# A change to a kernel

A Trainium2 kernel in raw Bass. Each change is traced through the code before it is run; then its result is given, and at the end why.

## The inputs

From the reference program:

~~~python
kernel_name = 'mk_gnn_preln_d2_gnn_r8_fe1c5e'
~~~

The reference program's inputs, by name, type and shape:

~~~text
x: float32 [6250, 128]
src: int32 [206250]
dst: int32 [206250]
edge_attr_128: float32 [206250, 128]
L0_gnn_W: float32 [128, 128]
L0_gnn_b: float32 [128]
L0_gnn_gamma: float32 [128]
L0_gnn_beta: float32 [128]
L1_gnn_u: float32 [64, 128]
L1_gnn_W1: float32 [384, 128]
L1_gnn_b1: float32 [128]
L1_gnn_W2: float32 [128, 128]
L1_gnn_b2: float32 [128]
L1_gnn_W3: float32 [128, 128]
L1_gnn_b3: float32 [128]
~~~

## The kernel

This version passes the check below. Parts that the changes do not touch are left out, as marked.

~~~python
import math
from contextlib import ExitStack
import concourse.bass as bass
from concourse import mybir
F32 = mybir.dt.float32
BF16 = mybir.dt.bfloat16
F16 = mybir.dt.float16
I32 = mybir.dt.int32
I16 = mybir.dt.int16
ALU = mybir.AluOpType
ACT = mybir.ActivationFunctionType
AX = mybir.AxisListType
P = 128
GT = 5
GE = GT * P
CG = 4
CT = CG * GT
W = 32
WT = 6
CP = CT * WT
WC = 96
R = 3
WN = 3
TS = 80
SPARES = 16
# ... lines 26 to 28 left out
def gnn_kernel(nc, x, src, dst, edge_attr, w_gcn, b_gcn, gamma, beta, u, w1, b1, w2, b2, w3, b3, out):
    N, D = x.shape
# ... lines 31 to 37 left out
    S = -(-E // (R * CT * P))
    STEPS = S
    GB = S * CG
# ... lines 41 to 43 left out
    AW = N + WC
# ... lines 45 to 63 left out
    with ExitStack() as ctx:
        def sb(name, shape, dt=F32, scope=ctx):
            return scope.enter_context(nc.sbuf_tensor(name, shape, dt))
        def bank(name, shape, scope):
            return scope.enter_context(nc.psum_tensor(name, shape, F32))
# ... lines 69 to 79 left out
        acc = sb("acc", [P, 2, AW])
        rel = sb("rel", [P, R, GT, GB], I16)
# ... lines 82 to 85 left out
        slot_now = sb("slot_now", [P, R, S])
# ... lines 87 to 91 left out
        iota_c = sb("iota_c", [P, WC])
# ... lines 93 to 127 left out
        before = sb("before", [P, GC + 1])
# ... lines 129 to 191 left out
        def gather_spares(pool, bounded, spare_in):
            pool.wait_ge(bounded, 1)
            pool.indirect_dma_start(spare_raw[:], None, src_elements,
                                    bass.IndirectOffsetOnAxis(ap=spare_int[:], axis=0)).then_inc(spare_in, 16)
        def turn_bases(pe, ps_base, bounded, based):
            pe.wait_ge(bounded, 1)
            pe.transpose(ps_base[0:1, 0:SPARES], spare[:, WN + 1:WN + 2], ident[0:SPARES, 0:SPARES]).then_inc(based, 1)
# ... lines 199 to 208 left out
        def turn_spares(pe, ps_keys, ps_lows, keyed, turned_back):
            pe.wait_ge(keyed, 1)
            pe.transpose(ps_keys[:, 0:SPARES], spare_keys[:], ident[0:SPARES, 0:SPARES])
            pe.transpose(ps_lows[:, 0:SPARES], spare_lows[:], ident[0:SPARES, 0:SPARES]).then_inc(turned_back, 1)
# ... lines 213 to 231 left out
        hot_ready, counted, low_made, placed_deg, deg_step = (
            sem(f"deg_{n}", degree) for n in "hot counted low_made placed step".split())
        BATCHES = CC // DB
        def make_hot(v, b):
# ... lines 236 to 239 left out
            v.tensor_tensor(hot[b % HOTS][:], offsets.unsqueeze(2).to_broadcast(whole),
                            iota_deg[:].unsqueeze(1).to_broadcast(whole), ALU.is_equal).then_inc(hot_ready, 1)
# ... lines 242 to 276 left out
        with ExitStack() as scope:
# ... lines 278 to 295 left out
            in_chunk = sb("in_chunk", [GB, CG], scope=scope)
            of_chunk = sb("of_chunk", [GB, S], scope=scope)
            by_slot = sb("by_slot", [GB, R, CG, W], scope=scope)
            by_count = sb("by_count", [GB, R, WT, CG, GT], scope=scope)
# ... lines 300 to 304 left out
            turn = [bank(f"turn{k}", [P, 8, P], scope) for k in range(2)]
            ps_turn = [turn[k][:, 0:BC, :].rearrange("p b f -> p (b f)") for k in range(2)]
            ps_lin = [turn[k][:, BC:2 * BC, :].rearrange("p b f -> p (b f)") for k in range(2)]
            ps_rows_t = bank("ps_rows_t", [P, 8, P], scope)
            low_rows = ps_rows_t[0:1, 0:BC, :].rearrange("a b f -> a (b f)")[:, 0:R * GB]
            high_rows = ps_rows_t[0:1, BC:2 * BC, :].rearrange("a b f -> a (b f)")[:, 0:R * GB]
            ps_x = bank("ps_x", [P, 512], scope)
            ps_y = bank("ps_y", [P, 512], scope)
# ... lines 313 to 325 left out
            assert BATCHES == 9
# ... lines 327 to 329 left out
            assert FB % X_PARTS == 0
            x_in = [sem(f"x_in{k}", scope) for k in range(X_PARTS + 1)]
            with nc.Block() as block:
                @block.sync
                def _(sp):
# ... lines 335 to 344 left out
                    for k, vec in enumerate((b_gcn, gamma, beta, b1, b2)):
# ... lines 346 to 348 left out
                    sp.dma_start(xs[0:TAILN, FB, :], x[FB * P:N, :]).then_inc(x_in[X_PARTS], 16)
# ... lines 350 to 362 left out
                def _(pool):
# ... lines 364 to 372 left out
                    for first, fill in ((last, NOWHERE), (last + OVER, 0.0), (last + GE, NOWHERE)):
                        ins = pool.affine_select(out=pen[:], in_=pen[:], compare_op=ALU.is_ge, fill=fill,
                                                 base=first - 1, pattern=[[-1, GE]], channel_multiplier=-GE)
                        link(ins)
                    pool.sem_inc(pen_ok, 1)
                    for target, pattern, base in (
                            (iota_c, [[1, WC]], 0), (iota_w, [[1, W]], 0), (iota_deg, [[1, WT], [0, CT]], 0),
                            (slot_row, [[0, CG], [1, W]], 0), (deg_row, [[1, WT], [0, CT]], 0)):
# ... lines 381 to 386 left out
                    for r in range(R):
                        whole = [GB, CG, W]
                        pool.tensor_tensor(by_slot[:, r], in_chunk[:].unsqueeze(2).to_broadcast(whole),
                                           lim[:, r:r + 1].unsqueeze(2).to_broadcast(whole), ALU.mult)
                    for r in range(R):
                        whole = [GB, WT, CG, GT]
                        ins = pool.tensor_tensor(by_count[:, r].rearrange("p n c t -> p n (c t)")
                                                 .rearrange("p n (c t) -> p n c t", t=GT),
                                                 in_chunk[:].unsqueeze(1).unsqueeze(3).to_broadcast(whole),
                                                 tile_min[:, r, :].unsqueeze(1).unsqueeze(1).to_broadcast(whole), ALU.mult)
# ... lines 397 to 422 left out
                    pool.memset(acc[:, 1, :], 0.0)
                    pool.wait_ge(consts, CONSTS)
                @block.vector
                def _(v):
# ... lines 427 to 430 left out
                    v.tensor_reduce(in_chunk[:], ident[0:GB, 0:GB].rearrange("p (n g) -> p g n", g=CG), AX.X, ALU.add)
                    v.tensor_reduce(of_chunk[:], ident[0:GB, 0:GB].rearrange("p (n g) -> p n g", g=CG), AX.X,
                                    ALU.add).then_inc(chosen, 1)
                    v.wait_ge(counting, 1)
                    v.tensor_copy(iota_node[:], count_row[0:CP, 0:P].unsqueeze(2).to_broadcast([CP, P, S]))
                    link(v.tensor_copy(iota_key[:], count_row[:].unsqueeze(2).to_broadcast([P, KEYS, 2])))
# ... lines 437 to 440 left out
                    v.tensor_reduce(tile_min[:], edge_f[:].rearrange("g r (t e) -> g r t e", t=GT), AX.X, ALU.min)
                    link(v.tensor_reduce(tile_max[:], raw_d[:].rearrange("g r (t e) -> g r t e", t=GT), AX.X, ALU.max))
# ... lines 443 to 450 left out
                    v.scalar_tensor_tensor(out=lim[:, 2 * R:], in0=widest[:, 0:1], scalar=float(W),
                                           in1=widest[:, 1:2], op0=ALU.mult, op1=ALU.max).then_inc(lims, 1)
                    for r in range(R):
                        v.tensor_tensor(drow[:, r, :].rearrange("g (t e) -> g t e", t=GT),
                                        edge_f[:, r, :].rearrange("g (t e) -> g t e", t=GT),
                                        tile_min[:, r, :].unsqueeze(2).to_broadcast([GB, GT, P]), ALU.subtract)\
# ... lines 457 to 474 left out
                    v.tensor_reduce(chunk_row[:, 0, :], low_rows.rearrange("a (c g) -> a c g", g=CG), AX.X, ALU.min)\
                     .then_inc(chunks_ok, 1)
                    v.tensor_reduce(chunk_row[:, 1, :], high_rows.rearrange("a (c g) -> a c g", g=CG), AX.X, ALU.max)
# ... lines 478 to 505 left out
                    def bn_part(c):
                        v.wait_ge(lin_saved, c + 1)
                        return v.bn_stats(bstats[:, c, :], h_t[:, c * NC:min(N, (c + 1) * NC)])
# ... lines 509 to 545 left out
                def _(act):
                    def save_turn(k):
                        act.wait_ge(turned, k + 1)
                        if k < R:
                            act.copy(drel[:, k * GB:(k + 1) * GB].rearrange("p g t -> p t g"), turn[k % 2][:, 0:GT, 0:GB])\
                               .then_inc(turn_read, 1)
                        else:
                            act.copy(rel[:, k - R], turn[k % 2][:, 0:GT, 0:GB]).then_inc(turn_read, 1)
# ... lines 554 to 564 left out
                    for c in range(CHUNKS + 1):
# ... lines 566 to 571 left out
                        if c >= 1:
                            k = c - 1
                            act.wait_ge(lin_ready, k + 1)
                            act.activation(h_t[:, k * NC:min(N, (k + 1) * NC)],
                                           ps_lin[k % 2][:, 0:min(N, (k + 1) * NC) - k * NC], ACT.Identity,
# ... lines 577 to 580 left out
                def _(pe):
                    def turn_rows(k):
# ... lines 583 to 586 left out
                        for t in range(GT):
                            ins = pe.transpose(turn[k % 2][:, t, 0:GB], rows.rearrange(order, t=GT)[:, t, :],
# ... lines 589 to 653 left out
        span = nc.values_load(span_int[0:1, 0:1], min_val=0, max_val=N * W)
        chunk_span = nc.values_load(span_int[0:1, 1:2], min_val=0, max_val=N)
        degree_passes = nc.snap(span // (W * WT) + 1)
        chunk_passes = nc.snap(chunk_span // WC + 1)
        with ExitStack() as scope:
            ps_tally = bank("ps_tally", [P, 512], scope)
            ps_degree = bank("ps_degree", [P, 512], scope)
            with nc.If(degree_passes > 1):
                with nc.Fori(1, degree_passes):
# ... lines 663 to 669 left out
                    with nc.Block() as block:
# ... lines 671 to 684 left out
                        def _(pe):
                            for b in range(BATCHES):
                                pe.wait_ge(hot_ready, b + 1)
                                with pe.Fori(0, DB) as c:
                                    pe.matmul(ps_tally[0:CP, bass.ds(c + b * DB, 1)],
                                              hot[b % HOTS][:, bass.ds(c, 1)].rearrange("p c n t -> p (c n t)"),
                                              ones_col[:], start=True, stop=True).then_inc(counted, 1)
                            for r in range(R):
# ... lines 693 to 696 left out
                                with pe.Fori(int(r == 0), S - int(r == R - 1)) as c:
                                    pe.matmul(ps_degree[:, 0:NB],
                                              low_hot[r][:, :, bass.ds(c, 1)].rearrange("p n c -> p (n c)"),
                                              block_hot[:, r, :, bass.ds(c, 1)].rearrange("p n c -> p (n c)"),
# ... lines 701 to 705 left out
        attr = sb("attr", [P, R * CG, GE])
# ... lines 707 to 712 left out
        x_again = attr[:].rearrange("p g e -> p (g e)")[:, 0:NB * P].rearrange("p (b f) -> p b f", f=P)
# ... lines 714 to 716 left out
        def load_attr(sp, a, groups):
            c, r = divmod(a, R)
            first = (r * GB + c * CG) * GE
            sp.dma_start(attr[:, r * CG:r * CG + groups, :],
                         edge_attr[first:first + groups * GE, :].rearrange("(g p t) f -> p g (t f)", p=P, t=GT))\
              .then_inc(attr_in[r], 16)
        KEY_BATCHES = -(-MC // KB)
        with ExitStack() as scope:
            scaled = sb("scaled", [P, CHUNKS, NC], scope=scope)
            spare_shift, spare_hot = (sb(n, [P, GC, SPARES], scope=scope) for n in ("spare_shift", "spare_hot"))
# ... lines 727 to 737 left out
            ps_rows = [bank(f"ps_rows{k}", [P, BC, P], scope) for k in range(ROWS)]
            ps_self = [bank(f"ps_self{k}", [P, NC], scope) for k in range(2)]
            ps_plan = bank("ps_plan", [P, 512], scope)
            ps_keys, ps_lows = (bank(n, [P, KB * P], scope) for n in ("ps_keys", "ps_lows"))
# ... lines 742 to 759 left out
            def held(b):
                return min(KB, MC - b * KB)
            with nc.Block() as block:
                @block.gpsimd
                def _(pool):
# ... lines 765 to 768 left out
                    def gather_sources(k):
# ... lines 770 to 772 left out
                        pool.indirect_dma_start(src_raw[:, k, :], None, src_elements,
                                                bass.IndirectOffsetOnAxis(ap=begin_int[:, k:k + 1], axis=0))\
# ... lines 775 to 783 left out
                    pool.memset(acc[:, 0, NB * P:], 0.0)
                @block.tensor
                def _(pe):
# ... lines 787 to 803 left out
                    def turn_keys(b):
# ... lines 805 to 809 left out
                        for k in range(held(b)):
# ... lines 811 to 854 left out
                def _(act):
# ... lines 856 to 870 left out
                    def save_low(b):
# ... lines 872 to 874 left out
                        act.copy(low_16[:, b % 2, 0:held(b), :], low_int[:, b % 2, 0:held(b), :]).then_inc(lows_ok, 1)
                    def save_keys(b):
                        n = min(held(b) * P, MAIN - b * KB * P)
                        part = slice(b * KB * P, b * KB * P + n)
                        act.wait_ge(keys_turned, b + 1)
                        act.copy(key[:, part], ps_keys[:, 0:n])
                        act.copy(src_lo[:, part], ps_lows[:, 0:n]).then_inc(keys_saved, 1)
# ... lines 882 to 898 left out
                def _(v):
# ... lines 900 to 906 left out
                    v.memset(h_t[:, N:], 0.0)
# ... lines 908 to 921 left out
                    link(v.tensor_tensor(begins[:], inner[:], plan_cum.unsqueeze(1).to_broadcast([P, WN + 1, GC]), ALU.add))
                    link(v.tensor_scalar(begins[:], begins[:], float(E), None, ALU.min))
                    v.tensor_copy(begin_int[:], begins[:, 0, :]).then_inc(begins_ok, 1)
                    link(v.tensor_tensor(sizes[:], begins[:, 1:, :],
                                         begins[:, 0, :].unsqueeze(1).to_broadcast([P, WN, GC]), ALU.subtract))
                    link(v.tensor_scalar(sizes_int[:, 0, :], sizes[:, WN - 1, :], float(P - 1), None, ALU.add))
                    v.tensor_scalar(sizes_16[:], sizes[:, :, 0:MC].unsqueeze(3).to_broadcast([P, WN, MC, 2]), FAR, None,
# ... lines 929 to 933 left out
                    def mark(n):
                        whole = [P, MC, P // 2, 2]
                        return v.tensor_tensor(passed[:, n].rearrange("p k (r b) -> p k r b", b=2),
                                               iota_edge.rearrange("p (r b) -> p r b", b=2).unsqueeze(1).to_broadcast(whole),
                                               sizes_16[:, n].unsqueeze(2).to_broadcast(whole), ALU.is_ge)
                    def count_spares():
                        v.wait_ge(before_ready, 1)
                        link(v.tensor_copy(before[:], plan_before))
                        link(v.tensor_scalar(span_row[:, 2:3], before[0:1, GC:], -0.75, float(W * WT) / SPARES, ALU.add, ALU.mult))
                        link(v.tensor_tensor(span_row[:, 3:4], span_row[:, 2:3], span_row[:, 0:1], ALU.max))
                        v.tensor_copy(more_int[:], span_row[:, 3:4])
                    def split_sources(b):
                        n = held(b)
# ... lines 947 to 992 left out
                def _(sp):
                    for a in range(R):
                        load_attr(sp, a, CG)
                    sp.dma_start(w1_sb[:], w1.rearrange("(k p) n -> p k n", p=P)).then_inc(mlp_in, 16)
                    sp.dma_start(w2_sb[:], w2).then_inc(mlp_in, 16)
                    sp.dma_start(w3_sb[:], w3).then_inc(mlp_in, 16)
                    sp.dma_start(b3_rows[:], b3.rearrange("(a n) -> a n", a=1).to_broadcast([P, P])).then_inc(mlp_in, 16)
        more = nc.values_load(more_int[0:1, 0:1], min_val=0, max_val=N * W)
        passes = nc.snap(more // (W * WT) + 1)
        OCT = 8
        QUAD = 4
        OCTS = TS // OCT
# ... lines 1005 to 1024 stand in the diff
            return OCTS * s if s <= SHORT else OCTS * (s - 1) + SPARES // OCT
        def first_tile(s):
            return MAIN if s == SHORT else TS * (s - (s > SHORT))
        with ExitStack() as scope:
# ... lines 1029 to 1041 stand in the diff
                "last_in spare_added").split())
            (spares_chosen, spares_summed, spares_bounded, spares_based, spare_in, spares_keyed, spares_turned) = (
                sem(f"pass_{n}", scope) for n in (
                "spares_chosen spares_summed spares_bounded spares_based spare_in spares_keyed spares_turned").split())
            pass_scratch = [counts_sb[k][:].rearrange("p h s -> p (h s)")[:, 0:2 * GC * SPARES].bitcast(F32)
                            .rearrange("p (k j) -> p k j", j=SPARES) for k in range(2)]
            pass_bank = [ps_counts[k][:].rearrange("p a b -> p (a b)") for k in range(2)]
            with nc.Fori(0, passes) as slot_pass:
                with nc.If(slot_pass > 0):
                    with nc.Block() as block:
                        @block.sync
                        def _(sp):
                            for s in (summed, last_in, x_loaded, *attr_in):
                                sp.sem_clear(s)
                            for a in range(R):
                                load_attr(sp, a, CG)
                        @block.tensor
                        def _(pe):
                            for s in (hots, built, saved, taken, spares_chosen, spares_keyed):
# ... lines 1061 to 1066 left out
                        def _(pool):
                            pool.dma_reset()
                            for s in (attr_hots, sums_saved, place_hots, placed, added,
# ... lines 1070 to 1074 left out
                    with nc.Block() as block:
# ... lines 1076 to 1085 left out
                        def _(v):
                            link = chained(v, pass_step)
                            v.tensor_scalar(iota_w[:], iota_w[:], float(W), None, ALU.add)
                            v.memset(key[:, 0:MAIN], NOWHERE)
                            v.tensor_scalar(slot_node[:], slot_node[:], float(W), None, ALU.add)
                            link(v.tensor_scalar(before[:], before[:], -float(SPARES), None, ALU.add))
# ... lines 1092 to 1097 left out
                with nc.Fori(0, chunk_passes) as chunk_pass:
                    with nc.If(chunk_pass > 0):
                        with nc.Block() as block:
                            @block.sync
                            def _(sp):
                                for s in (summed, last_in, x_loaded, *attr_in):
                                    sp.sem_clear(s)
                                for a in range(R):
                                    load_attr(sp, a, CG)
                            @block.tensor
                            def _(pe):
                                for s in (hots, built, saved, taken):
# ... lines 1110 to 1114 left out
                            def _(pool):
                                pool.dma_reset()
                                for s in (attr_hots, sums_saved, place_hots, placed, added,
# ... lines 1118 to 1120 left out
                            def _(v):
# ... lines 1122 to 1124 left out
                                v.tensor_scalar(slot_now[:], slot_now[:], -float(WC), None, ALU.add)
                                link(v.tensor_scalar(starts[:], starts[:], float(WC), None, ALU.add))
                                v.tensor_scalar(starts_int[:], starts[:], float(N), None, ALU.min)
                    with nc.Block() as block:
                        @block.sync
                        def _(sp):
                            for a in range(R, CC):
                                c, r = divmod(a, R)
                                sp.wait_ge(summed, a - R + 1)
                                groups = min(CG, FULL - r * GB - c * CG)
                                for g in range(groups, CG):
                                    sp.dma_start(attr[:, r * CG + g, :], attr_last).then_inc(last_in, 16)
                                if groups < CG:
                                    sp.wait_ge(last_in, 16 * (CG - groups))
                                load_attr(sp, a, groups)
                            sp.wait_ge(summed, CC)
                            for c in range(CHUNKS - 1):
                                sp.dma_start(x_again[:, c * BC:(c + 1) * BC, :], x_full[:, c * BC:(c + 1) * BC, :])\
                                  .then_inc(x_loaded, 16)
                            sp.wait_ge(x_loaded, 16 * (CHUNKS - 1))
                        @block.gpsimd
# ... lines 1146 to 1154 stand in the diff
                            def save_quad(s, k):
                                n = quads_before(s) + k
                                act.wait_ge(built, n + 1)
                                if k == 0 and s >= 2:
                                    act.wait_ge(multiplied, s - 1)
                                act.copy(counts_sb[s % 2][:].rearrange("p h (n t) -> p h n t", n=WN)
# ... lines 1161 to 1190 stand in the diff
                            base_regs = [v.alloc_register(f"base{j}") for j in range(SPARE_ADDS)]
                            def make_oct(s, b):
                                n = octs_before(s) + b
                                if n >= 2:
                                    v.wait_ge(built, 2 * (n - 1))
                                first = first_tile(s) + b * OCT
                                tiles = slice(first, first + OCT)
                                whole = [P, OCT // 2, P, 2]
                                v.tensor_tensor(lo_hot[:, n % 2],
                                                src_lo[:, tiles].rearrange("p (b c) -> p b c", c=2).unsqueeze(2)
                                                .to_broadcast(whole),
                                                iota_lo[:].unsqueeze(1).to_broadcast(whole), ALU.is_equal)
                                whole = [P, OCT // 2, KEYS, 2]
                                v.tensor_tensor(key_hot[:, n % 2],
                                                key[:, tiles].rearrange("p (b c) -> p b c", c=2).unsqueeze(2)
                                                .to_broadcast(whole),
                                                iota_key[:].unsqueeze(1).to_broadcast(whole), ALU.is_equal)\
# ... lines 1208 to 1224 stand in the diff
                                    v.wait_ge(taken, s)
                                new = ps_product[s % 2][:, 0:SLOTS].rearrange("p (n t) -> p t n", n=WN)
                                mine = acc[:, 0, first_tile(s) * WN:(first_tile(s) + TS) * WN].rearrange("p (t n) -> p t n", n=WN)
                                v.scalar_tensor_tensor(out=mine, in0=new, scalar=UNSCALE, in1=mine, op0=ALU.mult, op1=ALU.add)\
                                 .then_inc(taken, 1)
                            def take_spares():
                                v.wait_ge(multiplied, SHORT + 1)
# ... lines 1232 to 1245 stand in the diff
                                for j in range(SPARE_ADDS):
                                    if first + j >= 1:
                                        v.wait_ge(spare_added, first + j)
                                    start = v.snap(base_regs[j], min_val=0, max_val=N)
                                    win = acc[:, 0, bass.ds(start, WN)]
                                    v.tensor_tensor(win, win, spare_sums[:, first + j, :], ALU.add)\
# ... lines 1252 to 1299 stand in the diff
                                quad, c = divmod(q, QUAD)
                                if c == 0 and not (first and quad < 2):
                                    pe.wait_ge(saved, quads + quad - 1)
                                if q % OCT == 0:
                                    pe.wait_ge(hots, octs + q // OCT + 1)
                                held, pair = q // OCT % 2, q % OCT // 2
                                ins = pe.matmul(ps_counts[quad % 2][:, c, 0:KEYS], lo_hot[:, held, pair, :, q % 2],
                                                key_hot[:, held, pair, :, q % 2], start=True, stop=True)
                                if c == QUAD - 1:
                                    ins.then_inc(built, 1)
                            def multiply(side, parts, tiles=TS):
                                product = ps_product[side][:, 0:tiles * WN].rearrange("p (n t) -> p n t", n=WN)
                                counts = counts_sb[side][:].rearrange("p h (n t) -> p h n t", n=WN)[:, :, :, 0:tiles]
                                for part in parts:
                                    h, low = divmod(part, 2)
                                    ins = pe.matmul(ps_product[side][:, 0:SLOTS] if tiles == TS else product, table_sb[:, h, low, :],
                                                    counts_sb[side][:, h, :] if tiles == TS else counts[:, h], start=(part == 0),
# ... lines 1317 to 1343 stand in the diff
                                quads, octs = ((quads_before(s), octs_before(s)) if like >= 5 else (s * QUADS, s * OCTS))
                                for q in range(TS):
# ... lines 1346 to 1352 stand in the diff
                                        if LAG <= q < LAG + QUICK:
                                            multiply(1 - side, QUICK_PART[q - LAG], SPARES)
                                    elif q >= LAG and not first:
# ... lines 1356 to 1395 stand in the diff
                            with pe.Fori(2, (STEPS - 1) // 2) as i:
                                step(i, 1, 3)
                                step(i, 0, 4)
# ... lines 1399 to 1407 stand in the diff
            def ring(name):
                return sb(name, [P, 2, NC], scope=scope)
            xs = x_again
            stats = sb("stats2", [P, NB, 6], scope=scope)
            mean, var, rstd, shift = (sb(n, [P, NB], scope=scope) for n in ("mean2", "var2", "rstd2", "shift2"))
            relu_ring, h2_ring, h2t_ring, z1_ring, z2_ring, y_ring, x3_ring = (
                ring(n) for n in ("relu_ring", "h2_ring", "h2t_ring", "z1_ring", "z2_ring", "y_ring", "x3_ring"))
            ps_turn, ps_h2, ps_3 = ([bank(f"ps_{n}{k}", [P, NC], scope) for k in range(2)] for n in ("t", "h", "three"))
            ps_1, ps_2 = (bank(f"ps_{n}", [P, NC], scope) for n in ("one", "two"))
            (zeroed, b1u_done, b1u_ok, conv_turned, relu_ready, x1_ready, dve_step, var_ok, root_ok, norm_ok, h2_ready,
# ... lines 1418 to 1433 left out
            with nc.Block() as block:
                @block.sync
                def _(sp):
                    sp.wait_ge(zeroed, 1)
                    sp.dma_start(xs[0:TAILN, FB, :], x[FB * P:N, :]).then_inc(tail_in, 16)
                    for c in range(CHUNKS):
# ... lines 1440 to 1443 left out
                        else:
                            sp.dma_start(out[FB * P:N, :], rows_of[0:TAILN, 0, :]).then_inc(y_out[c % 2], 16)
# ... lines 1446 to 1448 left out
                def _(pool):
                    pool.memset(xs[:, FB, :], 0.0).then_inc(zeroed, 1)
                    for s in SLOTS_ALL:
# ... lines 1452 to 1457 left out
                        if M3_AT <= s < CHUNKS + M3_AT:
# ... lines 1459 to 1464 left out
                            pool.tensor_tensor(slot(x3_ring, c).rearrange("p (b f) -> p b f", b=width(c)),
                                               xs[:, c * BC:c * BC + width(c), :],
                                               b3_rows[:].unsqueeze(1).to_broadcast([P, width(c), P]), ALU.add)\
# ... lines 1468 to 1573 left out
                def _(pe):
                    def turn_sums(c):
                        if c >= 2:
                            pe.wait_ge(relu_ready, c - 1)
                        for k in range(width(c)):
                            b = c * BC + k
                            ins = pe.transpose(ps_turn[c % 2][:, k * P:(k + 1) * P], acc[:, 0, b * P:(b + 1) * P], ident[:])
# ... lines 1581 to 1586 left out
                    for s in range(0, CHUNKS + M3_AT):
# ... lines 1588 to 1604 left out
                        if M1_AT <= s < CHUNKS + M1_AT:
# ... lines 1606 to 1609 left out
                            pe.matmul(ps_1[:, 0:n], w1_sb[:, 1, :], acc[:, 1, c * NC:c * NC + n], start=True, stop=False)
# ... lines 1611 to 1628 left out
def kernel(**inputs):
# ... lines 1630 to 1635 left out
    for name in _INS:
        a = _np.ascontiguousarray(inputs[name])
        arrays[f"in_{name}_dram"] = a
        args.append(nc.dram_tensor(f"in_{name}_dram", a.shape, _mybir.dt.from_np(a.dtype), kind="ExternalInput").ap())
    for i, (shape, dtype) in enumerate(_OUTS):
        dt = _mybir.dt.from_np(_np.dtype(dtype))
        args.append(nc.dram_tensor(f"out_{i}_dram", shape, dt, kind="ExternalOutput").ap())
# ... lines 1643 to 1646 left out
~~~

## The check

Each version is built for the chip and then run in the instruction-level simulator with its race detector on. The run must end, and the outputs must be finite and agree with the reference within bounds. A version can fail by a data race, a semaphore race, a deadlock, NaN or inf, wrong values, a read of memory that it has not written, or a refusal by the build. The simulator fills memory that was never written with NaN and refuses most reads of bytes that still belong to an earlier tile.

## Change 1, to the kernel above

~~~diff
--- before.py
+++ after.py
@@ -1005,20 +1005,17 @@
         QUADS = TS // QUAD
         LAG = 4
         SLOTS = TS * WN
-        WIN = SLOTS
         PART = [range(2 * NB * j // TS, 2 * NB * (j + 1) // TS) for j in range(TS)]
-        SUM_AT = {q: (j, tiles) for j, places in enumerate(((6, 15), (32, 41), (58, 67)))
-                  for q, tiles in zip(places, (range(0, 3), range(3, GT)))}
+        SUM_AT, SHORT_SUM_AT, LAST_SUM_AT = 24, 10, 56
+        PLACE_AT, SHORT_PLACE_AT, LAST_PLACE_AT = 40, 15, 72
         PARTS = 2 * NB
         SHORT = STEPS - 2
         SHORT_PART = [range(PARTS * j // (SPARES - LAG), PARTS * (j + 1) // (SPARES - LAG)) for j in range(SPARES - LAG)]
-        SHORT_SUM_AT = {1: (0, range(0, 3)), 2: (0, range(3, GT)), 5: (1, range(0, 3)), 6: (1, range(3, GT)),
-                        10: (2, range(0, 3)), 11: (2, range(3, GT))}
         QUICK = 40
         QUICK_PART = [range(PARTS * j // QUICK, PARTS * (j + 1) // QUICK) for j in range(QUICK)]
         SPARE_ADDS = 8
         PLACES = R * S
-        assert WIN >= SLOTS and WIN + 2 * WC <= 512 and TS % (2 * OCT) == 0 and SPARES == 2 * OCT == 2 * SPARE_ADDS
+        assert SLOTS <= 512 and R * WC <= 512 and R * P <= 512 and TS % (2 * OCT) == 0 and SPARES == 2 * OCT == 2 * SPARE_ADDS
         def quads_before(s):
             return QUADS * s if s <= SHORT else QUADS * (s - 1) + SPARES // QUAD
         def octs_before(s):
@@ -1029,13 +1026,14 @@
             counts_sb = [sb(f"counts_sb{k}", [P, NB, SLOTS], F16, scope) for k in range(2)]
             lo_hot = sb("lo_hot", [P, 2, OCT // 2, P, 2], BF16, scope)
             key_hot = sb("key_hot", [P, 2, OCT // 2, KEYS, 2], BF16, scope)
-            attr_hot = sb("attr_hot", [P, 2, GT, CG, W], scope=scope)
-            place_hot = sb("place_hot", [P, 2, WC], scope=scope)
-            sums_sb = sb("sums_sb", [P, P], scope=scope)
+            attr_hot = sb("attr_hot", [P, R, GT, CG, W], scope=scope)
+            place_hot = sb("place_hot", [P, R, WC], scope=scope)
+            sums_sb = sb("sums_sb", [P, R, P], scope=scope)
             spare_sums = sb("spare_sums", [P, SPARES, WN], scope=scope)
             ps_counts = [bank(f"ps_counts{k}", [P, QUAD, 256], scope) for k in range(2)]
             ps_product = [bank(f"ps_product{k}", [P, 512], scope) for k in range(2)]
             ps_sums = bank("ps_sums", [P, 512], scope)
+            ps_place = bank("ps_place", [P, 512], scope)
             (pass_step, hots, built, saved, multiplied, taken, attr_hots, summed, sums_saved, place_hots, placed, added,
              last_in, spare_added) = (sem(n, scope) for n in (
                 "pass_step hots built saved multiplied taken attr_hots summed sums_saved place_hots placed added "
@@ -1146,9 +1144,9 @@
                         def _(pool):
                             for n in range(PLACES):
                                 s, kind = divmod(n, R)
-                                if n >= 2:
-                                    pool.wait_ge(placed, n - 1)
-                                pool.tensor_scalar(place_hot[:, n % 2, :], iota_c[:], slot_now[:, kind, s:s + 1], None,
+                                if n >= R:
+                                    pool.wait_ge(placed, n - R + 1)
+                                pool.tensor_scalar(place_hot[:, n % R, :], iota_c[:], slot_now[:, kind, s:s + 1], None,
                                                    ALU.is_equal).then_inc(place_hots, 1)
                         @block.scalar
                         def _(act):
@@ -1161,30 +1159,17 @@
                                          [:, :, :, k * QUAD:(k + 1) * QUAD],
                                          ps_counts[n % 2][:, :, 0:KEYS].rearrange("p t (h n) -> p h n t", n=WN))\
                                    .then_inc(saved, 1)
-                            def save_sums(s, j):
-                                a = s * R + j
-                                act.wait_ge(summed, a + 1)
-                                if a >= 1:
-                                    act.wait_ge(placed, a)
-                                act.copy(sums_sb[:], ps_sums[:, 0:P]).then_inc(sums_saved, 1)
+                            def save_sums(s):
+                                act.wait_ge(summed, R * (s + 1))
+                                if s >= 1:
+                                    act.wait_ge(placed, R * s)
+                                act.copy(sums_sb[:].rearrange("p j f -> p (j f)"), ps_sums[:, 0:R * P]).then_inc(sums_saved, 1)
                             for s in range(STEPS):
-                                if s == SHORT:
-                                    save_quad(s, 0)
-                                    save_sums(s, 0)
-                                    save_quad(s, 1)
-                                    save_sums(s, 1)
-                                    save_quad(s, 2)
-                                    save_quad(s, 3)
-                                    save_sums(s, 2)
-                                    continue
-                                for k in range(QUADS):
+                                sum_at = SHORT_SUM_AT if s == SHORT else LAST_SUM_AT if s > SHORT else SUM_AT
+                                for k in range(SPARES // QUAD if s == SHORT else QUADS):
+                                    if k == sum_at // QUAD:
+                                        save_sums(s)
                                     save_quad(s, k)
-                                    if k == 5:
-                                        save_sums(s, 0)
-                                    if k == 11:
-                                        save_sums(s, 1)
-                                    if k == 17:
-                                        save_sums(s, 2)
                         @block.vector
                         def _(v):
                             regs = [[v.alloc_register(f"start{k}_{j}") for j in range(R)] for k in range(2)]
@@ -1208,17 +1193,15 @@
                                  .then_inc(hots, 1)
                             def make_attr_hot(a):
                                 s, r = divmod(a, R)
-                                if a >= 2:
-                                    v.wait_ge(summed, a - 1)
+                                if a >= R:
+                                    v.wait_ge(summed, a - R + 1)
                                 whole = [P, GT, CG, W]
-                                v.tensor_tensor(attr_hot[:, a % 2], rel[:, r, :, s * CG:(s + 1) * CG].unsqueeze(3)
+                                v.tensor_tensor(attr_hot[:, r], rel[:, r, :, s * CG:(s + 1) * CG].unsqueeze(3)
                                                 .to_broadcast(whole),
                                                 iota_w[:].unsqueeze(1).unsqueeze(1).to_broadcast(whole),
                                                 ALU.is_equal).then_inc(attr_hots, 1)
                             def take_product(s):
                                 v.wait_ge(multiplied, s + 1)
-                                v.wait_ge(added, min(PLACES - 1, 3 * s + 5))
-                                v.wait_ge(placed, min(PLACES, 3 * s + 6))
                                 if s > SHORT:
                                     v.wait_ge(spare_added, SPARES)
                                 if s >= 1:
@@ -1232,14 +1215,16 @@
                                 v.wait_ge(taken, SHORT)
                                 new = ps_product[SHORT % 2][:, 0:SPARES * WN].rearrange("p (n t) -> p t n", n=WN)
                                 v.tensor_scalar(spare_sums[:], new, UNSCALE, None, ALU.mult).then_inc(taken, 1)
-                            def add(n, s, kind, side, window):
-                                v.wait_ge(placed, n + 1)
-                                if n >= 1:
-                                    v.wait_ge(added, n)
-                                start = v.snap(regs[s % 2][kind], min_val=0, max_val=N)
-                                win = acc[:, 1, bass.ds(start, WC)]
-                                new = ps_product[side][:, WIN + window * WC:WIN + (window + 1) * WC]
-                                v.tensor_tensor(win, win, new, ALU.add).then_inc(added, 1)
+                            def add(s):
+                                for kind in range(R):
+                                    n = R * s + kind
+                                    v.wait_ge(placed, n + 1)
+                                    if n >= 1:
+                                        v.wait_ge(added, n)
+                                    start = v.snap(regs[s % 2][kind], min_val=0, max_val=N)
+                                    win = acc[:, 1, bass.ds(start, WC)]
+                                    v.tensor_tensor(win, win, ps_place[:, kind * WC:(kind + 1) * WC], ALU.add)\
+                                     .then_inc(added, 1)
                             def add_spares(first):
                                 v.wait_ge(taken, SHORT + 1)
                                 v.load(base_regs, base_int[0:1, first:first + SPARE_ADDS])
@@ -1252,48 +1237,37 @@
                                      .then_inc(spare_added, 1)
                             def load_starts(s):
                                 v.load(regs[s % 2], starts_int[0:1, s, :])
-                            make_oct(0, 0)
-                            make_attr_hot(0)
+                            def make_attr_hots(s):
+                                for r in range(R):
+                                    make_attr_hot(R * s + r)
                             for s in range(STEPS):
+                                load_starts(s)
                                 if s == SHORT:
                                     make_oct(s, 0)
-                                    make_attr_hot(R * s + 1)
                                     make_oct(s, 1)
                                     take_product(s - 2)
-                                    add(3 * s - 1, s - 1, 2, s % 2, 0)
-                                    load_starts(s)
-                                    make_attr_hot(R * s + 2)
-                                    add(3 * s, s, 0, s % 2, 1)
-                                    make_attr_hot(R * s + 3)
-                                    add(3 * s + 1, s, 1, s % 2, 0)
                                     continue
                                 for b in range(OCTS):
-                                    if s + b >= 1:
-                                        make_oct(s, b)
-                                    if b == 1:
-                                        make_attr_hot(R * s + 1)
-                                    if b == 2:
-                                        if s >= 2:
-                                            take_product(s - 2)
-                                        if s >= 1:
-                                            add(3 * s - 1, s - 1, 2, s % 2, 0)
-                                    if b == 4:
-                                        make_attr_hot(R * s + 2)
-                                        load_starts(s)
-                                    if b == 5:
-                                        add(3 * s, s, 0, s % 2, 1)
-                                    if b == 7 and s < STEPS - 1:
-                                        make_attr_hot(R * s + 3)
-                                    if b == 8:
-                                        add(3 * s + 1, s, 1, s % 2, 0)
+                                    make_oct(s, b)
+                                    if s == 0 and b < R:
+                                        make_attr_hot(b)
+                                    if s > SHORT and b == 0:
+                                        make_attr_hots(s)
+                                    if s > SHORT and b == 1:
+                                        add(SHORT)
+                                    if s >= 2 and b == 2:
+                                        take_product(s - 2)
+                                    if s < SHORT and b == SUM_AT // OCT + 1:
+                                        make_attr_hots(s + 1)
+                                    if s < SHORT and b == PLACE_AT // OCT + 2:
+                                        add(s)
                                     if s > SHORT and b == 8:
                                         take_spares()
                                         add_spares(0)
                                     if s > SHORT and b == 9:
                                         add_spares(SPARE_ADDS)
-                            s = STEPS
-                            add(3 * s - 1, s - 1, 2, s % 2, 0)
-                            take_product(s - 1)
+                            add(STEPS - 1)
+                            take_product(STEPS - 1)
                         @block.tensor
                         def _(pe):
                             def build_tile(quads, octs, q, first):
@@ -1317,27 +1291,27 @@
                                                     stop=(part == 2 * NB - 1))
                                 if parts[-1] == 2 * NB - 1:
                                     ins.then_inc(multiplied, 1)
-                            def sum_attr(s, odd, j, tiles, first):
-                                held = (odd + j) % 2
-                                if tiles[0] == 0:
+                            def sum_attr(s, first):
+                                for j in range(R):
                                     pe.wait_ge(attr_hots, s * R + j + 1)
-                                    if not (first and j == 0):
-                                        pe.wait_ge(sums_saved, s * R + j)
+                                    if j == 0 and not first:
+                                        pe.wait_ge(sums_saved, s)
                                     pe.wait_ge(attr_in[j], s * 16 + 16)
-                                for t in tiles:
-                                    for g in range(CG):
-                                        ins = pe.matmul(ps_sums[g * W:(g + 1) * W, 0:P], attr_hot[:, held, t, g, :],
-                                                        attr[:, j * CG + g, t * P:(t + 1) * P],
-                                                        start=(t == 0), stop=(t == GT - 1))
-                                if tiles[-1] == GT - 1:
+                                    for t in range(GT):
+                                        for g in range(CG):
+                                            ins = pe.matmul(ps_sums[g * W:(g + 1) * W, j * P:(j + 1) * P],
+                                                            attr_hot[:, j, t, g, :],
+                                                            attr[:, j * CG + g, t * P:(t + 1) * P],
+                                                            start=(t == 0), stop=(t == GT - 1))
                                     ins.then_inc(summed, 1)
-                            def place(n, parity, side, window, first=False):
-                                pe.wait_ge(place_hots, n + 1)
+                            def place(s, first):
+                                pe.wait_ge(sums_saved, s + 1)
+                                pe.wait_ge(place_hots, s * R + R)
                                 if not first:
-                                    pe.wait_ge(added, n)
-                                pe.matmul(ps_product[side][:, WIN + window * WC:WIN + (window + 1) * WC],
-                                          sums_sb[:], place_hot[:, parity, :], start=True, stop=True)\
-                                  .then_inc(placed, 1)
+                                    pe.wait_ge(added, s * R)
+                                for j in range(R):
+                                    pe.matmul(ps_place[:, j * WC:(j + 1) * WC], sums_sb[:, j, :], place_hot[:, j, :],
+                                              start=True, stop=True).then_inc(placed, 1)
                             def step(i, odd, like):
                                 s, first = i * 2 - odd, like == 0
                                 side = odd
@@ -1346,7 +1320,6 @@
                                     build_tile(quads, octs, q, first)
                                     if q == LAG and not first:
                                         pe.wait_ge(saved, quads)
-                                        pe.wait_ge(added, s * 3 - 1)
                                         if like >= 3:
                                             pe.wait_ge(taken, s - 2)
                                     if like >= 5:
@@ -1356,40 +1329,25 @@
                                         multiply(1 - side, PART[q - LAG])
                                     if q < LAG and 2 <= like < 5:
                                         multiply(side, PART[TS - LAG + q])
-                                    if q in SUM_AT:
-                                        sum_attr(s, odd, *SUM_AT[q], first)
-                                    if q == 7 and not first:
-                                        pe.wait_ge(sums_saved, s * R)
-                                        place(s * 3 - 1, (odd + 1) % 2, side, 0)
-                                    if q == 28:
-                                        pe.wait_ge(sums_saved, s * R + 1)
-                                        place(s * 3, odd, side, 1, first)
-                                    if q == 52:
-                                        pe.wait_ge(sums_saved, s * R + 2)
-                                        place(s * 3 + 1, (odd + 1) % 2, side, 0)
+                                    if q == (LAST_SUM_AT if like >= 5 else SUM_AT):
+                                        sum_attr(s, first)
+                                    if q == (LAST_PLACE_AT if like >= 5 else PLACE_AT):
+                                        place(s, first)
                             def short_step():
-                                s, odd, side = SHORT, SHORT % 2, SHORT % 2
+                                s, side = SHORT, SHORT % 2
                                 for q in range(SPARES):
                                     build_tile(quads_before(s), octs_before(s), q, False)
                                     if q < LAG:
                                         multiply(side, PART[TS - LAG + q])
                                     if q == LAG:
                                         pe.wait_ge(saved, quads_before(s))
-                                        pe.wait_ge(added, s * 3 - 1)
                                         pe.wait_ge(taken, s - 2)
                                     if q >= LAG:
                                         multiply(1 - side, SHORT_PART[q - LAG])
-                                    if q in SHORT_SUM_AT:
-                                        sum_attr(s, odd, *SHORT_SUM_AT[q], False)
-                                    if q == 3:
-                                        pe.wait_ge(sums_saved, s * R)
-                                        place(s * 3 - 1, (odd + 1) % 2, side, 0)
-                                    if q == 8:
-                                        pe.wait_ge(sums_saved, s * R + 1)
-                                        place(s * 3, odd, side, 1)
-                                    if q == 13:
-                                        pe.wait_ge(sums_saved, s * R + 2)
-                                        place(s * 3 + 1, (odd + 1) % 2, side, 0)
+                                    if q == SHORT_SUM_AT:
+                                        sum_attr(s, False)
+                                    if q == SHORT_PLACE_AT:
+                                        place(s, False)
                             assert PART[0][0] == 0 and STEPS % 2
                             for s in range(3):
                                 step((s + 1) // 2, s % 2, s)
@@ -1399,9 +1357,6 @@
                             short_step()
                             step((STEPS - 1) // 2, 0, 5)
                             s, side = STEPS, STEPS % 2
-                            pe.wait_ge(sums_saved, R * s)
-                            pe.wait_ge(taken, s - 1)
-                            place(3 * s - 1, (side + 1) % 2, side, 0)
                             pe.wait_ge(saved, quads_before(s))
                             multiply(1 - side, range(PARTS))
         with ExitStack() as scope:
~~~

### Trace

1. Hunks in order.
- Constants: SUM_AT=24, SHORT 10, LAST 56; PLACE_AT=40, SHORT 15, LAST 72; WIN goes.
- Buffers: attr_hot and place_hot go from 2 to R=3 slots, sums_sb becomes [P,R,P], and PSUM tile ps_place is new.
- Pool: place_hot is indexed n % R and waits `placed, n - R + 1`.
- ACT: one save_sums(s) per step; sums_saved now counts steps.
- DVE: make_attr_hot uses slot r. take_product loses its added and placed waits. add(s) does three windows from ps_place. load_starts moves to the step head, and the schedule is rewritten.
- PE: sum_attr does all three j; place(s, first) does three matmuls. The waits on added at LAG go, as do the tail waits on sums_saved and taken.

2. PSUM space. ps_counts is 4*256*4 = 4096 B, 2 banks, twice: 4. ps_product takes 2, ps_sums 1, ps_place 1: total 8. The first scope already takes 2+2 (turn), 2 (ps_rows_t), 1+1, which is 8, so no bank is held outside scopes. It fits exactly.

3. SBUF grows by 2560 (attr_hot) + 384 + 1024 = 3968 B per partition. The total cannot be formed, since many sizes are left out.

4. Operands. ps_sums[:, 0:384] and ps_place[:, 0:288] stay inside one 2 KiB bank. In sum_attr each g writes its own 32-partition quadrant. Does `start=(t == 0)` for j=1 damage j=0? As the Trainium skill's PSUM page has it, the flag clears bits of the bank and quadrant, not data. Group j=0 is finished by then, so its values stay.

5. Attr hots. Step 0 makes a=0,1,2 at b=0,1,2. At b=4 of step s, make_attr_hots(s+1) waits summed >= 3s+r+1. PE sums at q=24, needing oct 3, and DVE has issued octs 0..4 by then. For SHORT they are made at step SHORT-1; for the last step at b=0, waiting on sums from q=10 of the short step. No cycle.

6. ACT. At k=6 save_sums(s) waits summed 3(s+1) and placed 3s. PE reaches q=24 needing only saved quads 0..4 of the step, all before save_sums. Place at q=40 waits sums_saved s+1, which ACT gives before quad 6. Short step: k=2, with the sum at q=10 needing quad 0 saved, and place at 15 needing quads 0 and 1 saved plus the sums. Last: k=14, sum at 56, place at 72. Deadlock is not found there.

7. ps_sums and sums_sb reuse. PE waits `sums_saved, s` before j=0, and ACT waits placed R*s before overwriting sums_sb. place_hot n waits placed n-2, which is place n-3 finished. All ordered.

8. Registers. load_starts(s) writes regs[s%2], last used by add(s-2). add(SHORT) runs after load_starts(SHORT+1), which uses the other set. starts_int comes from DVE in an earlier block; slot_now crosses to Pool over that same block boundary with no semaphore, so the boundary carries the order.

9. ps_product. Product s-1 begins at q=4 of step s after `taken, s-2`. The tail now multiplies product STEPS-1 into bank 0 with only `saved`. Was product SHORT-1 read from bank 0 first? take_product(SHORT-1) runs at b=2 of the last step. take_spares at b=8 executes `v.wait_ge(taken, SHORT)`, and make_oct(last,9) follows it; PE q=72 waits for that oct's hots. The removed taken wait is thereby replaced. take_product's dropped waits concerned windows that no longer share this bank.

10. ps_place is the new shared bank. PE: three matmuls at columns 0:96, 96:192, 192:288, each `.then_inc(placed, 1)`, with nothing between them. DVE, kind 0: `v.wait_ge(placed, n + 1)` with n=R*s, then it reads columns 0:96. So kind 0 asks only for the first matmul. Per the Trainium skill's PSUM page, TensorE writing and VectorE reading one bank and quadrant at the same time collide even at disjoint columns. Does something else order the j=1 and j=2 matmuls before that read?

11. Regular step, s < SHORT. add(s) is at b=7, after make_oct(s,7), which waits built >= 2*(octs+6), or quads through tile 47. Place is issued at q=40, ahead of those builds, and the skill's TensorE page says matmuls complete in program order. All three places are done before kind 0 reads.

12. Short step. add(SHORT) is at b=1 of the last step. With X = octs_before(STEPS-1), make_oct waits built 2X, whose last increment is on tile q=15 of the short step. Inside that iteration the order is build_tile(15), multiply, then place(s, False). The place matmuls come after the increment. make_attr_hots waits only for summed, earlier still. DVE then passes `placed` 3*SHORT+1 and reads ps_place[:, 0:96], while PE may be writing 96:192 and 192:288 of the same bank on the same partitions. Nothing orders the two.

13. Last step. add(STEPS-1) follows make_oct(last,9), whose wait covers tiles through 63. Place is at q=72. The spare_added and taken waits are DVE's own chain. Kind 0 again waits for one matmul of three, so this pair is unordered as well. In time, octs and spare adds on DVE may let PE finish first, but that is chance, not a wait. The reverse direction is safe: place(s) waits added s*R.

14. Does the old text guard such pairs? It held take_product behind `placed, min(PLACES, 3*s+6)` and PE behind `added, s*3-1` where windows shared a product bank, which treats same-bank access as needing order. The new add holds no matching wait.

15. Weighing: values, counts and slot reuse hold; space and deadlock show no fault. The weak place is add(SHORT), then add(STEPS-1): VectorE reads ps_place after the first increment while two more matmuls into that bank are unordered with it. The forecast is a PSUM bank conflict reported as a race. The remaining doubt is whether the detector judges by order or by actual overlap in time.

Verdict before the run: it fails with a data race (chance of passing: 39 in 100).

### Result

The version failed with a data race.

~~~text
PsumBankConflict: PSUM bank conflict (core 0): DVE READ(ps_place) and the earlier PE WRITE(ps_place) both use PSUM bank 7, partitions 0-31, and nothing orders them: the earlier instruction is PE instruction #6649 and engine DVE is only synchronized with PE instructions through #6647.
Prior Instruction I-7611 :  PE Matmult out=[dt.float32@ps_place_set+192:[[512, 128], [1, 96]]] in=[dt.float32@place_hot_set+192:[[288, 128], [1, 96]], dt.float32@sums_sb_set+256:[[384, 128], [1, 128]]] start_tensor_calc=True stop_tensor_calc=True tile_size=(128, 128) tile_position=(0, 0)  update:S[placed]++1
Current Instruction I-5714 : DVE TensorTensor out=[dt.float32@acc_set:R[DVE_tmp_5719][[12692, 128], [1, 96]]] in=[dt.float32@acc_set:R[DVE_tmp_5719][[12692, 128], [1, 96]], dt.float32@ps_place_set:[[512, 128], [1, 96]]] op=AluOpType.add  update:S[added]++1
~~~

## Trying a fix

Steps 10, 12 and 13 found it: PE #6649 writes ps_place+192, the j=2 matmul, while DVE reads columns 0:96 as kind 0, synchronized only through #6647, the j=0 matmul. Every kind must wait for all R increments of placed, which also covers add(SHORT) and add(STEPS-1).

~~~diff
--- before.py
+++ after.py
@@ -1219,5 +1219,5 @@
                                 for kind in range(R):
                                     n = R * s + kind
-                                    v.wait_ge(placed, n + 1)
+                                    v.wait_ge(placed, R * (s + 1))
                                     if n >= 1:
                                         v.wait_ge(added, n)
~~~

Each add now starts after all three place matmuls, and the next place still waits for `added, s * R`, so ps_place is ordered both ways. No deadlock follows: place(SHORT) needs no oct of the last step, and place(STEPS-1) needs only octs issued before its add. The remaining risk is a second fault hidden behind this one, in the tail's use of ps_product, the register loads or left-out lines; that looks modest. Chance of passing: 86 in 100.

The patched version passed the check.

The run confirms that, with this wait, the race and any fault hidden behind it are absent from the check; the patched version was not run on a chip. It cures the fault and gives up only the overlap that collided. "Every kind must wait" is too strong: once kind 0 has waited for `R * (s + 1)`, kinds 1 and 2 find the count reached. No other place needs mending.

## Why change 1 failed

The deciding rule is the Trainium skill's PSUM page: TensorE writing and VectorE reading one bank and quadrant together collide even at disjoint columns, with wrong read data. Before the change the wait was the same, but windows were placed one at a time, each behind `pe.wait_ge(added, n)`, so no later place could run beside the read. On a chip, accesses that overlap would raise `PSUM_COLLISION` and the run would complete with status 1004; this version was not run on one.

The trace in hindsight. The forecast was right, and by the real cause. Step 10 found the one-of-three wait; step 12 decided it by showing that the last `built` increment of the short step precedes its places. The result settles the doubt in step 15: the checker judges by order ("nothing orders them"). The pass of the patched version, which changes only this wait, fits steps 2 and 3 on space and step 9 on the dropped `taken` wait. The second place, in step 13, is closed there too, since the same new wait serves every call. Step 8 leaned on block boundaries whose lines are partly left out.

To carry over. When several matmuls that each raise a semaphore write one PSUM bank in the same quadrant, and nothing orders the later ones after another engine's access there, check that the first such access is ordered after the last of them, by its own wait or by an earlier one as in step 11. Check the short and last steps too, since disjoint columns do not separate accesses.
